# A change to a kernel

A Trainium2 kernel in raw Bass. Each change is traced through the code before it is run; then its result is given, and at the end why.

## The inputs

The reference program's inputs, by name, type and shape:

~~~text
L0_attn_a_hidden_states: float32 [8, 1024, 256]
L0_attn_a_mu_x: float32 [256]
L0_attn_a_W_x1: float32 [160, 256]
L0_attn_a_W_x2: float32 [256, 160]
L0_attn_a_x_bias: float32 [5, 256]
L0_attn_a_W_r: float32 [128, 256]
L0_attn_a_W_k: float32 [128, 256]
L0_attn_a_W_v: float32 [256, 256]
L0_attn_a_W_g: float32 [256, 256]
L0_attn_a_A_w: float32 [64, 256]
L0_attn_a_B_w: float32 [128, 64]
L0_attn_a_b_w: float32 [128]
L0_attn_a_bonus: float32 [4, 32]
L0_attn_a_gn_weight: float32 [256]
L0_attn_a_gn_bias: float32 [256]
L0_attn_a_W_o: float32 [256, 256]
L0_attn_b_Wqkv: float32 [256, 768]
L0_attn_b_bqkv: float32 [768]
L0_attn_b_Wout: float32 [256, 256]
L0_attn_b_bout: float32 [256]
L0_ffn_fast_b: float32 [16, 16]
L0_ffn_w_fc: float32 [1024, 256]
L0_ffn_w_proj: float32 [256, 1024]
L0_ffn_u: float32 [1024, 16]
L0_ffn_v: float32 [16, 256]
L0_ffn_gate: float32 []
~~~

## The kernel

This version passes the check below. Parts that the changes do not touch are left out, as marked.

~~~python
import math
from contextlib import ExitStack
import numpy as np
from concourse import mybir
F32 = mybir.dt.float32
F32R = mybir.dt.float32r
ALU = mybir.AluOpType
ACT = mybir.ActivationFunctionType
AX = mybir.AxisListType
P = 128
BATCH, SEQ, DIM = 8, 1024, 256
KT = DIM // P
TOKENS = BATCH * SEQ
TILES = TOKENS // P
BANK = 512
CHUNK = BANK
CT = CHUNK // P
CHUNKS = TOKENS // CHUNK
EPS = 1e-5
HEADS_A, KD, VD, LOWRANK, GATERANK, MIXES = 4, 128, 256, 32, 64, 5
HK, HV = KD // HEADS_A, VD // HEADS_A
SUB = 32
DIAG = 6
TREE = 7
HIDDEN, RANK = 1024, 16
HT = HIDDEN // P
HEADS, HD, GROUP = 16, 16, 4
GROUPS = HEADS // GROUP
QB = SEQ // P
HALVES = SEQ // BANK
MAIN = 3 * HD
BIASROWS = 4 * QB
SHIFTROW = 96
STACK = SHIFTROW + 2
def round12(a):
    m, e = np.frexp(np.asarray(a, np.float64))
    return np.ldexp(np.rint(m * 4096) / 4096, e).astype(np.float32)
def hi_lo(a):
    hi = round12(a)
    return hi, round12(a - hi)
def slopes():
    start = 2 ** (-2 ** (-(math.log2(HEADS) - 3)))
    return np.asarray([start ** i for i in range(HEADS)], dtype=np.float32)
SLOPE_LO = [h for h in range(HEADS) if hi_lo(slopes()[h])[1] != 0]
def constants():
    c = {"c_ident": np.eye(P, dtype=np.float32)}
    s, t = np.arange(P)[:, None] % SUB, np.arange(SUB)[None, :]
    parts = [s == t]
    for level in range(DIAG - 1):
        m = 1 << level
        parts.append((s // (2 * m) == t // (2 * m)) & (s // m % 2 == 0) & (t // m % 2 == 1))
    c["c_mask"] = np.stack(parts, 1).astype(np.float32).reshape(P, DIAG * SUB)
    q = np.arange(SEQ)
    picked = (q[None, :] // P == np.arange(QB)[:, None]).astype(np.float32)
    c["c_qbias"] = np.concatenate([picked * (q % P)] * 2 + [picked] * 2).astype(np.float32)
    i, j = np.arange(QB)[:, None], q[None, :] // P
    sign = np.sign(i - j)
    near = np.arange(P)
    kbias, diag = [], []
    for h, slope in enumerate(slopes().astype(np.float64)):
        a, b = hi_lo(-slope * sign), hi_lo(slope * (sign * (q % P) - P * np.abs(i - j)))
        kbias.append(np.concatenate([a[0], a[1], b[0], b[1]]))
        d = hi_lo(-slope * np.abs(near[:, None] - near[None, :]))
        diag += [d[0]] + [d[1]] * (h in SLOPE_LO)
    c["c_kbias"] = np.stack(kbias)
    c["c_diag"] = np.stack(diag, 1)
    return {k: np.ascontiguousarray(v) for k, v in c.items()}
class Queue:
    def __init__(self, sem):
        self.sem, self.items, self.count, self.reached = sem, [], 0, {}
    def do(self, issue):
        self.items.append([issue, None, 0])
    def wait(self, *tokens):
        for sem, value in tokens:
            if self.reached.get(sem.name, 0) < value:
                self.reached[sem.name] = value
                self.items.append([None, sem, value])
    def mark(self):
        last = self.items[-1]
        if last[1] is None:
            self.count += 1
            last[1], last[2] = self.sem, 1
            self.marked = (self.sem, self.count)
        return self.marked
    def emit(self, engine):
        for issue, sem, value in self.items:
            if issue is None:
                engine.wait_ge(sem, value)
            elif sem is None:
                issue(engine)
            else:
                issue(engine).then_inc(sem, value)
        self.items = []
class Lane:
    def __init__(self, sem):
        self.sem, self.count = sem, 0
    def start(self, queue, out, in_):
        self.count += 16
        queue.items.append([lambda e: e.dma_start(out, in_), self.sem, 16])
        return (self.sem, self.count)
class Slot:
    def __init__(self, buf):
        self.buf, self.read = buf, ()
class Ring:
    def __init__(self, bufs):
        self.slots, self.n = [Slot(b) for b in bufs], 0
    def take(self):
        self.n += 1
        return self.slots[(self.n - 1) % len(self.slots)]
def matmul(pe, out, lhsT, rhs, start=True, stop=True, tile=None):
    if tile is None:
        pe.do(lambda e: e.matmul(out, lhsT, rhs, start=start, stop=stop))
    else:
        pe.do(lambda e: e.matmul(out, lhsT, rhs, start=start, stop=stop, tile_position=tile))
def transpose(pe, out, in_, ident):
    pe.do(lambda e: e.transpose(out, in_, ident))
def activation(act, out, in_, func, bias=0.0, scale=1.0):
    act.do(lambda e: e.activation(out, in_, func, bias=bias, scale=scale))
def copy(q, out, in_):
    q.do(lambda e: e.tensor_copy(out, in_))
def act_copy(act, out, in_):
    act.do(lambda e: e.activation(out, in_, ACT.Copy))
def tensor2(q, out, a, b, op):
    q.do(lambda e: e.tensor_tensor(out, a, b, op))
def scalar2(q, out, in_, s1, s2, op0, op1):
    q.do(lambda e: e.tensor_scalar(out, in_, s1, s2, op0, op1))
def scalar1(q, out, in_, s1, op0):
    q.do(lambda e: e.tensor_scalar(out, in_, s1, None, op0))
def fused(dve, out, in0, scalar, in1, op0, op1):
    dve.do(lambda e: e.scalar_tensor_tensor(out=out, in0=in0, scalar=scalar, in1=in1, op0=op0, op1=op1))
def reduce(dve, out, in_, op, negate=False, absolute=False):
    dve.do(lambda e: e.tensor_reduce(out, in_, axis=AX.X, op=op, negate=negate, apply_absolute_value=absolute))
def memset(q, out, value):
    q.do(lambda e: e.memset(out, value))
def spread(ap, n):
    return ap.unsqueeze(len(ap.shape)).to_broadcast(list(ap.shape) + [n])
def token_tiles(dram):
    return dram.rearrange("b (t p) c -> p (b t) c", p=P)
def words(ap):
    return ap.bitcast(F32)
class Pipeline:
    def __init__(self):
        self.steps = {}
    def together(self, *stages):
        running = [[s[0], s[1], 0, s[2] if len(s) > 2 else 1.0] for s in stages if s is not None]
        while running:
            stage = min(running, key=lambda r: (r[2] + 0.5) / (self.steps.get(r[0], 16) * r[3]))
            if next(stage[1], running) is running:
                self.steps[stage[0]] = max(stage[2], 1)
                running.remove(stage)
            stage[2] += 1
class Core:
    def __init__(self, nc, ctx):
        self.nc = nc
        sem = lambda n: ctx.enter_context(nc.semaphore(n))
        self.pe, self.act, self.dve = Queue(sem("pe_done")), Queue(sem("act_done")), Queue(sem("dve_done"))
        self.pool, self.sp = Queue(sem("pool_done")), Queue(sem("sp_done"))
        self.banks = ctx.enter_context(nc.psum_tensor("banks", [P, 8, BANK], F32))
    def run(self):
        with self.nc.Block() as block:
            block.sync(self.sp.emit)
            block.tensor(self.pe.emit)
            block.scalar(self.act.emit)
            block.vector(self.dve.emit)
            block.gpsimd(self.pool.emit)
class Normalizer:
    def __init__(self, core, sb, name, tiles):
        self.core, self.tiles = core, tiles
        self.stats = sb(f"{name}_stats", [P, tiles, 6])
        self.mean_var = sb(f"{name}_mean_var", [P, tiles, 2])
        self.rstd = sb(f"{name}_rstd", [P, tiles])
        self.minus_half = sb(f"{name}_minus_half", [P, tiles])
        memset(core.pool, self.minus_half[:, :], -0.5)
        self.ready = core.pool.mark()
        self.applied = ()
    def statistics(self, x, arrived):
        dve, pool = self.core.dve, self.core.pool
        dve.wait(*arrived, *self.applied)
        for i in range(self.tiles):
            dve.do(lambda e, i=i: e.bn_stats(self.stats[:, i, :], x[:, i, :]))
        dve.wait(dve.mark())
        for i in range(self.tiles):
            dve.do(lambda e, i=i: e.bn_aggr(self.mean_var[:, i, :], self.stats[:, i, :]))
        pool.wait(self.ready, dve.mark())
        scalar1(pool, self.rstd[:, :], self.mean_var[:, :, 1], EPS, ALU.add)
        pool.wait(pool.mark())
        tensor2(pool, self.rstd[:, :], self.rstd[:, :], self.minus_half[:, :], ALU.pow)
        return pool.mark()
    def scale(self, out, x, i):
        scalar2(self.core.dve, out, x[:, i, :], self.mean_var[:, i, 0:1], self.rstd[:, i:i + 1],
                ALU.subtract, ALU.mult)
def recurrent_mixer(core, x_in, x_out, d):
    nc, pe, act, dve, pool, sp, banks = core.nc, core.pe, core.act, core.dve, core.pool, core.sp, core.banks
    with ExitStack() as ctx:
        sb = lambda n, s, dt=F32: ctx.enter_context(nc.sbuf_tensor("a_" + n, s, dt))
        lane = lambda n: Lane(ctx.enter_context(nc.semaphore("a_" + n)))
        C2 = 2 * SUB
        X_BUFS = 5
        ident, mask = sb("ident", [P, P]), sb("mask", [P, DIAG * SUB])
# ... lines 200 to 207 left out
        xs = [sb(f"x{i}", [P, CT, DIM]) for i in range(X_BUFS)]
# ... lines 209 to 225 left out
        diag = sb("diag", [P, HEADS_A, SUB])
        pair = Ring([sb(f"pair{i}", [P, HEADS_A, P]) for i in range(2)])
# ... lines 228 to 232 left out
        sums, rstd, half = sb("sums", [P, CT * HEADS_A]), sb("rstd", [P, CT * HEADS_A]), sb("half", [P, CT * HEADS_A])
        weights = lane("weights")
        loads, stores = [lane(f"load{i}") for i in range(X_BUFS)], [lane(f"store{i}") for i in range(X_BUFS)]
# ... lines 236 to 240 left out
        done = {}
        got = lambda what, c: done.get((what, c), ())
        def load_x(c):
            if c < CHUNKS:
                sp.wait(*got("stored", c - X_BUFS))
                done["x", c] = (loads[c % X_BUFS].start(sp, xs[c % X_BUFS][:, :, :],
                                                        token_tiles(x_in)[:, c * CT:(c + 1) * CT, :]),)
# ... lines 248 to 262 left out
        loaded = weights.start(sp, gn_b[:, :], d["gn_bias"].partition_broadcast(P))
# ... lines 264 to 271 left out
        for e in (pe, act, dve, pool):
            e.wait(loaded, zeroed)
        bank = lambda i: banks[:, i, :]
        front, back = Ring([bank(0), bank(1)]), Ring([bank(2), bank(3)])
# ... lines 276 to 328 left out
            def mix_in(n):
                s = mix.take()
                for kt in range(KT):
                    b = front.take()
                    pe.wait(z_done, *b.read)
                    matmul(pe, b.buf, w_x2[:, n, kt * P:(kt + 1) * P], z[:, n * LOWRANK // P, :])
                    dve.wait(pe.mark(), *s.read)
                    fused(dve, s.buf[:, kt, :], b.buf, x_bias[:, n, kt:kt + 1], delta[:, kt, :], ALU.add, ALU.mult)
                    b.read = (dve.mark(),)
                pool.wait(dve.mark())
                tensor2(pool, s.buf[:, :, :], s.buf[:, :, :], xt[:, :, 1:], ALU.add)
                return s, pool.mark()
            def project(w, s, mixed, rows=P):
                b = front.take()
                pe.wait(mixed, *b.read)
                for kt in range(KT):
                    matmul(pe, b.buf[0:rows, :], w[:, kt, :], s.buf[:, kt, :], kt == 0, kt == KT - 1)
                s.read = (pe.mark(),)
                return b, pe.mark()
# ... lines 348 to 403 left out
        def recur(c):
# ... lines 405 to 436 left out
            def pair_products(i):
# ... lines 438 to 470 left out
                products.read = (dve.mark(), act.mark())
                act.wait(turned, *keys.read)
                act_copy(act, keys.buf[:, :], b.buf[:, 0:P])
                b.read = (act.mark(),)
# ... lines 475 to 529 left out
        def finish(c):
# ... lines 531 to 573 left out
            for i in range(CT):
                b = back.take()
                pe.wait(turned, *b.read)
                for kt in range(KT):
                    matmul(pe, b.buf[:, 0:DIM], o_t[:, kt, i * P:(i + 1) * P], w_o[:, kt, :], kt == 0, kt == KT - 1)
# ... lines 579 to 585 left out
            done["stored", c] = (stores[c % X_BUFS].start(sp, token_tiles(x_out)[:, c * CT:(c + 1) * CT, :], x[:, :, :]),)
# ... lines 587 to 594 left out
def feed_forward(core, x_in, x_out, d, tag):
    nc, pe, act, dve, pool, sp, banks = core.nc, core.pe, core.act, core.dve, core.pool, core.sp, core.banks
    with ExitStack() as ctx:
        sb = lambda n, s, dt=F32: ctx.enter_context(nc.sbuf_tensor(f"{tag}_{n}", s, dt))
        lane = lambda n: Lane(ctx.enter_context(nc.semaphore(f"{tag}_{n}")))
        COPIES = 3
        ROWS = COPIES * SUB
        ident = sb("ident", [P, P])
# ... lines 603 to 617 left out
        X_BUFS = 4
        xs = [sb(f"x{i}", [P, CT, DIM]) for i in range(X_BUFS)]
# ... lines 620 to 631 left out
        weights = lane("weights")
# ... lines 633 to 638 left out
        loaded = weights.start(sp, gate[:, :], d["gate"].to_broadcast([P, 1]))
# ... lines 640 to 643 left out
        for e in (pe, act, dve, pool):
            e.wait(loaded, zeroed)
        def ternary(w, rows, cols, scale, out_t):
            reduce(dve, scale[:, 0:rows], w[:, :, :], ALU.add, absolute=True)
# ... lines 648 to 686 left out
        for kt in range(KT):
# ... lines 688 to 699 left out
        for kt in range(KT):
            b = front.take()
            dve.wait(*( () if kt == 0 else (pe.mark(),)))
            scalar1(dve, diagonal[:, :], ident[:, :], scale_proj[:, kt:kt + 1], ALU.mult)
            pe.wait(dve.mark(), *b.read)
# ... lines 705 to 710 left out
        done = {}
        got = lambda what, c: done.get((what, c), ())
        loads, stores = [lane(f"load{i}") for i in range(X_BUFS)], [lane(f"store{i}") for i in range(X_BUFS)]
        def load_x(c):
            if c < CHUNKS:
                sp.wait(*got("stored", c - X_BUFS))
                done["x", c] = (loads[c % X_BUFS].start(sp, xs[c % X_BUFS][:, :, :],
                                                        token_tiles(x_in)[:, c * CT:(c + 1) * CT, :]),)
# ... lines 719 to 801 left out
            done["stored", c] = (stores[c % X_BUFS].start(sp, token_tiles(x_out)[:, c * CT:(c + 1) * CT, :], x[:, :, :]),)
# ... lines 803 to 805 left out
        for c in range(-1, CHUNKS):
            pipeline.together(("down", down(c)) if c >= 0 else None, ("up", up(c + 1)) if c + 1 < CHUNKS else None)
        for s in stores:
            sp.wait((s.sem, s.count))
        core.run()
def attention(core, x_in, x_out, d):
    nc, pe, act, dve, pool, sp, banks = core.nc, core.pe, core.act, core.dve, core.pool, core.sp, core.banks
    with ExitStack() as ctx:
        sb = lambda n, s, dt=F32: ctx.enter_context(nc.sbuf_tensor("b_" + n, s, dt))
        lane = lambda n: Lane(ctx.enter_context(nc.semaphore("b_" + n)))
        GW = GROUP * HD
        VW = HD + 1
        SLOT = P // GROUP
        ident, ident_r = sb("ident", [P, P]), sb("ident_r", [P, P], F32R)
        tables = sb("tables", [P, HEADS + len(SLOPE_LO), P], F32R)
        w_qk = sb("w_qk", [P, KT, GROUPS, 2 * GW])
        w_v, w_out = sb("w_v", [P, KT, DIM]), sb("w_out", [P, KT, DIM])
        b_qk, scale_qk = sb("b_qk", [P, GROUPS]), sb("scale_qk", [P, 1])
        b_v, b_out = sb("b_v", [P, DIM]), sb("b_out", [P, DIM])
        SETS = 3
        q_stack = sb("q_stack", [STACK, SETS * GROUP, SEQ], F32R)
        k_stack = sb("k_stack", [STACK, SETS * GROUP, SEQ], F32R)
        X_BUFS = 2
        AHEAD = 1.3
        xs = [sb(f"x{i}", [P, QB, DIM]) for i in range(X_BUFS)]
        xn = Ring([sb(f"xn{i}", [P, DIM]) for i in range(2)])
        xn_ts = [sb(f"xn_t{i}", [P, KT, SEQ]) for i in range(2)]
        qk = Ring([sb("qk", [P, BANK])])
        qk_hi, qk_lo = sb("qk_hi", [P, SEQ], F32R), sb("qk_lo", [P, SEQ], F32R)
        vs = [sb(f"v{i}", [P, QB, HEADS, VW]) for i in range(2)]
        half_max = sb("half_max", [P, GROUP * QB, HALVES])
        row_max = sb("row_max", [P, 2, GROUP * QB])
        shift = sb("shift", [2 * GROUP * QB, P], F32R)
        p_t = Ring([sb(f"p_t{i}", [P, 2, BANK]) for i in range(3)])
        pv = sb("pv", [P, BANK])
        recip = sb("recip", [P, CT * GROUP])
        att = sb("att", [P, QB, DIM])
        att_t = Ring([sb(f"att_t{i}", [P, KT, P]) for i in range(2)])
        shift_dram = [nc.dram_tensor(f"b_shift_dram{i}", (2, GROUP, SEQ), F32R, kind="Internal").ap() for i in range(2)]
        scores = Ring([banks[:, 0:2, :], banks[:, 2:4, :]])
        values = Slot(banks[:, 4, :])
        misc = Ring([banks[:, i, :] for i in (5, 6, 7)])
        norm = Normalizer(core, sb, "norm", QB)
        weights, tables_lane = lane("weights"), lane("tables")
        memset(pool, words(q_stack[:, :, :]), 0.0)
        memset(dve, words(k_stack[:, :, :]), 0.0)
        dve.wait(dve.mark())
        memset(dve, words(k_stack[SHIFTROW:STACK, :, :]), 1.0)
        pool.wait(pool.mark(), dve.mark())
        for s in range(SETS * GROUP):
            tables_lane.start(pool, q_stack[MAIN:MAIN + BIASROWS, s, :], d["c_qbias"])
        tables_lane.start(pool, tables[:, :, :], d["c_diag"])
        k_bias = nc.dram_tensor("b_k_bias", (HEADS, BIASROWS, SEQ), F32R, kind="Internal").ap()
        cast = tables_lane.start(pool, k_bias, d["c_kbias"])
        weights.start(sp, ident[:, :], d["c_ident"])
        for kt in range(KT):
            rows = d["Wqkv"][kt * P:(kt + 1) * P, :]
            for part in range(2):
                weights.start(sp, w_qk[:, kt, :, part * GW:(part + 1) * GW],
                              rows[:, part * DIM:(part + 1) * DIM].rearrange("p (g n) -> p g n", g=GROUPS))
            weights.start(sp, w_v[:, kt, :], rows[:, 2 * DIM:3 * DIM])
        weights.start(sp, w_out[:, :, :], d["Wout"].rearrange("(k p) n -> p k n", p=P))
        for g in range(GROUPS):
            for part in range(2):
                lo = part * DIM + g * GW
                weights.start(sp, b_qk[part * GW:(part + 1) * GW, g:g + 1],
                              d["bqkv"][lo:lo + GW].rearrange("(p a) -> p a", a=1))
        weights.start(sp, b_v[:, :], d["bqkv"][2 * DIM:3 * DIM].partition_broadcast(P))
        loaded = weights.start(sp, b_out[:, :], d["bout"].partition_broadcast(P))
        memset(dve, scale_qk[0:GW, :], HD ** -0.5)
        memset(dve, scale_qk[GW:P, :], 1.0)
        for v in vs:
            memset(dve, v[:, :, :, HD:VW], 1.0)
        filled = pool.mark()
        memset(dve, values.buf, 0.0)
        for e in (pe, act, dve, pool, sp):
            e.wait(loaded, cast, filled, dve.mark())
        copy(dve, ident_r[:, :], ident[:, :])
        pe.wait(dve.mark())
        done = {}
        got = lambda what, g: done.get((what, g), ())
        stack_lane = [lane(f"stack{i}") for i in range(SETS)]
        shift_out, shift_in = lane("shift_out"), [lane(f"shift_in{i}") for i in range(2)]
        loads, stores = [lane(f"load{i}") for i in range(X_BUFS)], [lane(f"store{i}") for i in range(X_BUFS)]
        def load_x(b):
            if b < BATCH:
                sp.wait(*got("stored", b - X_BUFS))
                done["x", b] = (loads[b % X_BUFS].start(sp, xs[b % X_BUFS][:, :, :],
                                                        token_tiles(x_in)[:, b * QB:(b + 1) * QB, :]),)
        def table(h):
            at = h + sum(other < h for other in SLOPE_LO)
            return [tables[:, at + i, :] for i in range(1 + (h in SLOPE_LO))]
        def add_block_bias(out, h):
            parts = table(h)
            for n, t in enumerate(parts):
                matmul(pe, out, ident_r[:, :], t, False, n == len(parts) - 1)
        def normalize(b):
            x, xn_t = xs[b % X_BUFS], xn_ts[b % 2]
            rstd_done = norm.statistics(x, got("x", b))
            dve.wait(rstd_done)
            yield
            for i in range(0, QB, 2):
                scaled = []
                for j in range(2):
                    s = xn.take()
                    dve.wait(*s.read)
                    norm.scale(s.buf[:, :], x, i + j)
                    scaled.append((s, dve.mark()))
                yield
                m = misc.take()
                pe.wait(*m.read)
                for j, (s, done_scaling) in enumerate(scaled):
                    pe.wait(done_scaling)
                    for kt in range(KT):
                        at = (kt * 2 + j) * P
                        transpose(pe, m.buf[:, at:at + P], s.buf[:, kt * P:(kt + 1) * P], ident[:, :])
                    s.read = (pe.mark(),)
                act.wait(pe.mark(), *got("projected", b - 2), *got("v_made", b - 2))
                act_copy(act, xn_t[:, :, i * P:(i + 2) * P], m.buf.rearrange("p (k n) -> p k n", k=KT))
                m.read = (act.mark(),)
                yield
            norm.applied = (dve.mark(),)
            done["xn", b] = (act.mark(),)
        def make_values(b):
            xn_t, v = xn_ts[b % 2], vs[b % 2]
            by_head = lambda ap: ap.rearrange("p (h n) -> p h n", n=HD)
            pe.wait(*got("xn", b))
            for i in range(QB):
                m = misc.take()
                pe.wait(*m.read)
                for kt in range(KT):
                    matmul(pe, m.buf[:, 0:DIM], xn_t[:, kt, i * P:(i + 1) * P], w_v[:, kt, :],
                           kt == 0, kt == KT - 1)
                dve.wait(pe.mark(), *got("scored", (b - 1) * GROUPS - 1))
                tensor2(dve, v[:, i, :, 0:HD], by_head(m.buf[:, 0:DIM]), by_head(b_v[:, :]), ALU.add)
                m.read = (dve.mark(),)
                yield
            done["v_made", b] = (pe.mark(), dve.mark())
        def make_stacks(g):
            b, hg, slot0 = g // GROUPS, g % GROUPS, g % SETS * GROUP
            xn_t = xn_ts[b % 2]
            pe.wait(*got("xn", b))
            for half in range(HALVES):
                m, s, cols = misc.take(), qk.take(), slice(half * BANK, (half + 1) * BANK)
                pe.wait(*m.read)
                for kt in range(KT):
                    matmul(pe, m.buf, w_qk[:, kt, hg, :], xn_t[:, kt, cols], kt == 0, kt == KT - 1)
                dve.wait(pe.mark(), *s.read)
                scalar2(dve, s.buf[:, :], m.buf, b_qk[:, hg:hg + 1], scale_qk[:, 0:1], ALU.add, ALU.mult)
                m.read = (dve.mark(),)
                act.wait(dve.mark(), *got("stacked", g - 1))
                act_copy(act, qk_hi[:, cols], s.buf[:, :])
                pool.wait(act.mark(), *got("stacked", g - 1))
                tensor2(pool, qk_lo[:, cols], s.buf[:, :], qk_hi[:, cols].bitcast(F32), ALU.subtract)
                s.read = (pool.mark(),)
                yield
            done["qk", g] = (pe.mark(),)
            if hg == GROUPS - 1:
                done["projected", b] = (pe.mark(),)
            sp.wait(act.mark(), pool.mark(), *got("scored", g - SETS))
            for i in range(GROUP):
                s, rows_q = slot0 + i, slice(i * HD, (i + 1) * HD)
                rows_k = slice(GW + i * HD, GW + (i + 1) * HD)
                for at, (qpart, kpart) in enumerate(((qk_hi, qk_hi), (qk_hi, qk_lo), (qk_lo, qk_hi))):
                    to = slice(at * HD, (at + 1) * HD)
                    stack_lane[g % SETS].start(sp, words(q_stack[to, s, :]), words(qpart[rows_q, :]))
                    stack_lane[g % SETS].start(sp, words(k_stack[to, s, :]), words(kpart[rows_k, :]))
                stacked = stack_lane[g % SETS].start(sp, words(k_stack[MAIN:MAIN + BIASROWS, s, :]), words(k_bias[hg * GROUP + i]))
            done["stacked", g] = (stacked,)
        def find_maxima(g):
            hg, slot0 = g % GROUPS, g % SETS * GROUP
            pe.wait(*got("stacked", g))
            for i in range(GROUP):
                for qb in range(QB):
                    s = slot0 + i
                    for half in range(HALVES):
                        m = misc.take()
                        pe.wait(*m.read)
                        here = qb // CT == half
                        matmul(pe, m.buf, q_stack[0:SHIFTROW, s, qb * P:(qb + 1) * P],
                               k_stack[0:SHIFTROW, s, half * BANK:(half + 1) * BANK], True, not here)
                        if here:
                            at = qb % CT * P
                            add_block_bias(m.buf[:, at:at + P], hg * GROUP + i)
                        dve.wait(pe.mark(), *got("max", g - 1))
                        reduce(dve, half_max[:, i * QB + qb, half:half + 1], m.buf, ALU.max, negate=True)
                        m.read = (dve.mark(),)
                    yield
            dve.wait(dve.mark(), *got("turned", g - 1))
            reduce(dve, row_max[:, 0, :], half_max[:, :, :], ALU.min)
            done["max", g] = (dve.mark(),)
            dve.wait(dve.mark())
            copy(dve, row_max[:, 1, :], row_max[:, 0, :])
            m = misc.take()
            pe.wait(dve.mark(), *m.read)
            rows = 2 * GROUP * QB
            transpose(pe, m.buf[0:rows, 0:P], row_max[:, :, :].rearrange("p a n -> p (a n)"), ident[:, :])
            done["turned", g] = (pe.mark(),)
            act.wait(pe.mark(), *got("shift_out", g - 1))
            act_copy(act, shift[:, :], m.buf[0:rows, 0:P])
            dve.wait(act.mark())
            lo = slice(rows // 2, rows)
            tensor2(dve, shift[lo, :], m.buf[lo, 0:P], shift[lo, :].bitcast(F32), ALU.subtract)
            m.read = (dve.mark(),)
            sp.wait(dve.mark(), *got("shift_in", g - 2))
            out = shift_out.start(sp, words(shift_dram[g % 2].rearrange("a h (b n) -> (a h b) n", n=P)), words(shift[:, :]))
            done["shift_out", g] = (out,)
            sp.wait(out)
            done["shift_in", g] = (shift_in[g % 2].start(sp, words(q_stack[SHIFTROW:STACK, slot0:slot0 + GROUP, :]), words(shift_dram[g % 2])),)
        def attend(g):
            b, hg, slot0 = g // GROUPS, g % GROUPS, g % SETS * GROUP
            v = vs[b % 2]
            pe.wait(*got("shift_in", g), *got("v_made", b))
            for half in range(HALVES):
                qcols, pending = slice(half * BANK, (half + 1) * BANK), []
                def weigh(kb, halves_of_group):
                    if kb == 0:
                        pe.wait(*values.read)
                    for slot, exped in halves_of_group:
                        pe.wait(exped)
                    for i in range(GROUP):
                        slot = halves_of_group[i // 2][0]
                        matmul(pe, values.buf[i * SLOT:i * SLOT + VW, :], v[:, kb, hg * GROUP + i, :],
                               slot.buf[:, i % 2, :], kb == 0, kb == QB - 1, tile=(0, i * SLOT))
                    for slot, _ in halves_of_group:
                        slot.read = (pe.mark(),)
                for kb in range(QB):
                    made = []
                    for pair in range(2):
                        sc = scores.take()
                        pe.wait(*sc.read)
                        for j in range(2):
                            i = pair * 2 + j
                            here = kb // CT == half
                            matmul(pe, sc.buf[:, j, :], k_stack[0:STACK, slot0 + i, kb * P:(kb + 1) * P],
                                   q_stack[0:STACK, slot0 + i, qcols], True, not here)
                            if here:
                                at = kb % CT * P
                                add_block_bias(sc.buf[:, j, at:at + P], hg * GROUP + i)
                        if pair == 0 and pending:
                            scored = pe.mark()
                            weigh(*pending.pop())
                        else:
                            scored = pe.mark()
                        s = p_t.take()
                        act.wait(scored, *s.read)
                        activation(act, s.buf[:, :, :], sc.buf, ACT.Exp)
                        sc.read = (act.mark(),)
                        made.append((s, act.mark()))
                        yield
                    pending.append((kb, made))
                weigh(*pending.pop())
                if half == HALVES - 1:
                    done["scored", g] = (pe.mark(),)
                act.wait(pe.mark(), *got("pv_read", 0))
                act_copy(act, pv[:, :], values.buf)
                values.read = (act.mark(),)
                m = misc.take()
                pe.wait(act.mark(), *m.read)
                for i in range(CT):
                    transpose(pe, m.buf[:, i * P:(i + 1) * P], pv[:, i * P:(i + 1) * P], ident[:, :])
                done["pv_read", 0] = (pe.mark(),)
                slots = m.buf.rearrange("p (t h n) -> p t h n", t=CT, h=GROUP)
                dve.wait(pe.mark(), *got("att_read", b - 1), *got("normalized", 0))
                dve.do(lambda e, slots=slots: e.reciprocal(recip[:, :].rearrange("p (t h) -> p t h", t=CT), slots[:, :, :, HD]))
                dve.wait(dve.mark())
                tensor2(dve, att[:, half * CT:(half + 1) * CT, hg * GW:(hg + 1) * GW].rearrange("p t (h n) -> p t h n", n=HD),
                        slots[:, :, :, 0:HD], spread(recip[:, :].rearrange("p (t h) -> p t h", t=CT), HD), ALU.mult)
                m.read = done["normalized", 0] = (dve.mark(),)
                yield
            if hg == GROUPS - 1:
                pe.wait(dve.mark())
                turned = []
                for i in range(QB + 1):
                    if i < QB:
                        m, t = misc.take(), att_t.take()
                        pe.wait(*m.read)
                        for kt in range(KT):
                            transpose(pe, m.buf[:, kt * P:(kt + 1) * P], att[:, i, kt * P:(kt + 1) * P], ident[:, :])
                        act.wait(pe.mark(), *t.read)
                        act_copy(act, t.buf[:, :, :], m.buf[:, 0:DIM].rearrange("p (k n) -> p k n", k=KT))
                        m.read = (act.mark(),)
                        done["att_read", b] = (pe.mark(),)
                        turned.append((t, act.mark()))
                        if i == 0:
                            continue
                    t, copied = turned[i - 1]
                    m = misc.take()
                    pe.wait(copied, *m.read)
                    for kt in range(KT):
                        matmul(pe, m.buf[:, 0:DIM], t.buf[:, kt, :], w_out[:, kt, :], kt == 0, kt == KT - 1)
                    t.read = (pe.mark(),)
                    tile = xs[b % X_BUFS][:, i - 1, :]
                    dve.wait(pe.mark())
                    tensor2(dve, tile, tile, m.buf[:, 0:DIM], ALU.add)
                    m.read = (dve.mark(),)
                    pool.wait(dve.mark())
                    tensor2(pool, tile, tile, b_out[:, :], ALU.add)
                    yield
                sp.wait(pool.mark())
                done["stored", b] = (stores[b % X_BUFS].start(sp, token_tiles(x_out)[:, b * QB:(b + 1) * QB, :],
                                                              xs[b % X_BUFS][:, :, :]),)
        load_x(0)
        groups = BATCH * GROUPS
        pipeline = Pipeline()
        for g in range(1 - GROUPS, groups):
            b, last = (g - 1) // GROUPS + 1, g % GROUPS == GROUPS - 1
            if g % GROUPS == 0:
                load_x(b + 1)
            pipeline.together(
                (f"attend{last}", attend(g)) if g >= 0 else None,
                ("maxima", find_maxima(g + 1), AHEAD) if 0 <= g + 1 < groups else None,
                ("stacks", make_stacks(g + 2), 3 * AHEAD) if 0 <= g + 2 < groups else None,
                ("values", make_values(b)) if last and b < BATCH else None,
                ("normalize", normalize(b)) if g % GROUPS == 1 and b < BATCH else None)
        for s in stores:
            sp.wait((s.sem, s.count))
        core.run()
def build(nc, d, out):
    with ExitStack() as ctx:
        core = Core(nc, ctx)
        between = [nc.dram_tensor(f"x{i}", (BATCH, SEQ, DIM), F32, kind="Internal").ap() for i in range(3)]
        recurrent_mixer(core, d["hidden_states"], between[0], d)
        feed_forward(core, between[0], between[1], d, "ffn1")
        attention(core, between[1], between[2], d)
        feed_forward(core, between[2], out, d, "ffn2")
BY_PARTITION = ("mu_x", "x_bias")
TRANSPOSED = ("W_x1", "W_x2", "W_r", "W_k", "W_v", "W_g", "A_w", "B_w", "W_o", "fast_b")
def lay_out(name, a):
    a = np.asarray(a)
    if name in TRANSPOSED:
        a = a.T
    if name in BY_PARTITION:
        a = np.moveaxis(a.reshape(a.shape[:-1] + (-1, P)), -1, 0)
    return np.ascontiguousarray(a.reshape(1, 1) if a.ndim == 0 else a)
def kernel(**inputs):
# ... lines 1142 to 1145 left out
    for name, a in list(inputs.items()) + list(constants().items()):
# ... lines 1147 to 1149 left out
        d[short] = nc.dram_tensor(short, a.shape, mybir.dt.from_np(a.dtype), kind="ExternalInput").ap()
    out = nc.dram_tensor("out", (BATCH, SEQ, DIM), F32, kind="ExternalOutput").ap()
# ... lines 1152 to 1154 left out
~~~

## The check

Each version is built for the chip and then run in the instruction-level simulator with its race detector on. The run must end, and the outputs must be finite and agree with the reference within bounds. A version can fail by a data race, a semaphore race, a deadlock, NaN or inf, wrong values, a read of memory that it has not written, or a refusal by the build. The simulator fills memory that was never written with NaN and refuses most reads of bytes that still belong to an earlier tile.

## Change 1, to the kernel above

~~~diff
--- before.py
+++ after.py
@@ -3,6 +3,7 @@
 import numpy as np
 from concourse import mybir
 F32 = mybir.dt.float32
+BF16 = mybir.dt.bfloat16
 F32R = mybir.dt.float32r
 ALU = mybir.AluOpType
 ACT = mybir.ActivationFunctionType
@@ -32,16 +33,23 @@
 BIASROWS = 4 * QB
 SHIFTROW = 96
 STACK = SHIFTROW + 2
-def round12(a):
+def rounded(a, bits):
     m, e = np.frexp(np.asarray(a, np.float64))
-    return np.ldexp(np.rint(m * 4096) / 4096, e).astype(np.float32)
+    return np.ldexp(np.rint(m * 2 ** bits) / 2 ** bits, e).astype(np.float32)
 def hi_lo(a):
-    hi = round12(a)
-    return hi, round12(a - hi)
+    hi = rounded(a, 12)
+    return hi, rounded(a - hi, 12)
+def thirds(a):
+    parts = [rounded(a, 8)]
+    while len(parts) < 3 and np.any(parts[0] != a):
+        parts.append(rounded(a - sum(p.astype(np.float64) for p in parts), 8))
+    return parts
 def slopes():
     start = 2 ** (-2 ** (-(math.log2(HEADS) - 3)))
     return np.asarray([start ** i for i in range(HEADS)], dtype=np.float32)
-SLOPE_LO = [h for h in range(HEADS) if hi_lo(slopes()[h])[1] != 0]
+def block_bias(h):
+    near = np.arange(P)
+    return thirds(-float(slopes()[h]) * np.abs(near[:, None] - near[None, :]))
 def constants():
     c = {"c_ident": np.eye(P, dtype=np.float32)}
     s, t = np.arange(P)[:, None] % SUB, np.arange(SUB)[None, :]
@@ -52,18 +60,18 @@
     c["c_mask"] = np.stack(parts, 1).astype(np.float32).reshape(P, DIAG * SUB)
     q = np.arange(SEQ)
     picked = (q[None, :] // P == np.arange(QB)[:, None]).astype(np.float32)
-    c["c_qbias"] = np.concatenate([picked * (q % P)] * 2 + [picked] * 2).astype(np.float32)
+    c["c_qrows"] = np.concatenate([picked * (q % P)] * 2 + [picked] * 2 +
+                                  [np.zeros((SHIFTROW - MAIN - BIASROWS, SEQ))]).astype(np.float32)
+    c["c_krows"] = np.repeat([0.0, 1.0], [SHIFTROW - MAIN - BIASROWS, STACK - SHIFTROW])[:, None] \
+        .repeat(SEQ, 1).astype(np.float32)
     i, j = np.arange(QB)[:, None], q[None, :] // P
     sign = np.sign(i - j)
-    near = np.arange(P)
-    kbias, diag = [], []
-    for h, slope in enumerate(slopes().astype(np.float64)):
+    kbias = []
+    for slope in slopes().astype(np.float64):
         a, b = hi_lo(-slope * sign), hi_lo(slope * (sign * (q % P) - P * np.abs(i - j)))
         kbias.append(np.concatenate([a[0], a[1], b[0], b[1]]))
-        d = hi_lo(-slope * np.abs(near[:, None] - near[None, :]))
-        diag += [d[0]] + [d[1]] * (h in SLOPE_LO)
     c["c_kbias"] = np.stack(kbias)
-    c["c_diag"] = np.stack(diag, 1)
+    c["c_block"] = np.stack([part for h in range(HEADS) for part in block_bias(h)], 1)
     return {k: np.ascontiguousarray(v) for k, v in c.items()}
 class Queue:
     def __init__(self, sem):
@@ -816,8 +824,9 @@
         GW = GROUP * HD
         VW = HD + 1
         SLOT = P // GROUP
-        ident, ident_r = sb("ident", [P, P]), sb("ident_r", [P, P], F32R)
-        tables = sb("tables", [P, HEADS + len(SLOPE_LO), P], F32R)
+        ident, ident_b = sb("ident", [P, P]), sb("ident_b", [P, P], BF16)
+        first_table = np.cumsum([0] + [len(block_bias(h)) for h in range(HEADS)]).tolist()
+        tables = sb("tables", [P, first_table[-1], P], BF16)
         w_qk = sb("w_qk", [P, KT, GROUPS, 2 * GW])
         w_v, w_out = sb("w_v", [P, KT, DIM]), sb("w_out", [P, KT, DIM])
         b_qk, scale_qk = sb("b_qk", [P, GROUPS]), sb("scale_qk", [P, 1])
@@ -836,7 +845,7 @@
         half_max = sb("half_max", [P, GROUP * QB, HALVES])
         row_max = sb("row_max", [P, 2, GROUP * QB])
         shift = sb("shift", [2 * GROUP * QB, P], F32R)
-        p_t = Ring([sb(f"p_t{i}", [P, 2, BANK]) for i in range(3)])
+        p_t = Ring([sb(f"p_t{i}", [P, 2, BANK]) for i in range(4)])
         pv = sb("pv", [P, BANK])
         recip = sb("recip", [P, CT * GROUP])
         att = sb("att", [P, QB, DIM])
@@ -847,16 +856,12 @@
         misc = Ring([banks[:, i, :] for i in (5, 6, 7)])
         norm = Normalizer(core, sb, "norm", QB)
         weights, tables_lane = lane("weights"), lane("tables")
-        memset(pool, words(q_stack[:, :, :]), 0.0)
-        memset(dve, words(k_stack[:, :, :]), 0.0)
-        dve.wait(dve.mark())
-        memset(dve, words(k_stack[SHIFTROW:STACK, :, :]), 1.0)
-        pool.wait(pool.mark(), dve.mark())
-        for s in range(SETS * GROUP):
-            tables_lane.start(pool, q_stack[MAIN:MAIN + BIASROWS, s, :], d["c_qbias"])
-        tables_lane.start(pool, tables[:, :, :], d["c_diag"])
         k_bias = nc.dram_tensor("b_k_bias", (HEADS, BIASROWS, SEQ), F32R, kind="Internal").ap()
-        cast = tables_lane.start(pool, k_bias, d["c_kbias"])
+        bias_cast = tables_lane.start(pool, k_bias, d["c_kbias"])
+        every_slot = lambda ap: ap.unsqueeze(1).to_broadcast([ap.shape[0], SETS * GROUP, SEQ])
+        tables_lane.start(pool, q_stack[MAIN:SHIFTROW, :, :], every_slot(d["c_qrows"]))
+        tables_lane.start(pool, k_stack[MAIN + BIASROWS:STACK, :, :], every_slot(d["c_krows"]))
+        tables_cast = tables_lane.start(pool, tables[:, :, :], d["c_block"])
         weights.start(sp, ident[:, :], d["c_ident"])
         for kt in range(KT):
             rows = d["Wqkv"][kt * P:(kt + 1) * P, :]
@@ -878,9 +883,9 @@
             memset(dve, v[:, :, :, HD:VW], 1.0)
         filled = pool.mark()
         memset(dve, values.buf, 0.0)
-        for e in (pe, act, dve, pool, sp):
-            e.wait(loaded, cast, filled, dve.mark())
-        copy(dve, ident_r[:, :], ident[:, :])
+        for e in (pe, act, dve, pool):
+            e.wait(loaded, filled, dve.mark())
+        copy(dve, ident_b[:, :], ident[:, :])
         pe.wait(dve.mark())
         done = {}
         got = lambda what, g: done.get((what, g), ())
@@ -892,13 +897,9 @@
                 sp.wait(*got("stored", b - X_BUFS))
                 done["x", b] = (loads[b % X_BUFS].start(sp, xs[b % X_BUFS][:, :, :],
                                                         token_tiles(x_in)[:, b * QB:(b + 1) * QB, :]),)
-        def table(h):
-            at = h + sum(other < h for other in SLOPE_LO)
-            return [tables[:, at + i, :] for i in range(1 + (h in SLOPE_LO))]
         def add_block_bias(out, h):
-            parts = table(h)
-            for n, t in enumerate(parts):
-                matmul(pe, out, ident_r[:, :], t, False, n == len(parts) - 1)
+            for n in range(first_table[h], first_table[h + 1]):
+                matmul(pe, out, ident_b[:, :], tables[:, n, :], False, n == first_table[h + 1] - 1)
         def normalize(b):
             x, xn_t = xs[b % X_BUFS], xn_ts[b % 2]
             rstd_done = norm.statistics(x, got("x", b))
@@ -936,7 +937,7 @@
                 for kt in range(KT):
                     matmul(pe, m.buf[:, 0:DIM], xn_t[:, kt, i * P:(i + 1) * P], w_v[:, kt, :],
                            kt == 0, kt == KT - 1)
-                dve.wait(pe.mark(), *got("scored", (b - 1) * GROUPS - 1))
+                dve.wait(pe.mark(), *got("weighed", (b - 1) * GROUPS - 1))
                 tensor2(dve, v[:, i, :, 0:HD], by_head(m.buf[:, 0:DIM]), by_head(b_v[:, :]), ALU.add)
                 m.read = (dve.mark(),)
                 yield
@@ -962,7 +963,7 @@
             done["qk", g] = (pe.mark(),)
             if hg == GROUPS - 1:
                 done["projected", b] = (pe.mark(),)
-            sp.wait(act.mark(), pool.mark(), *got("scored", g - SETS))
+            sp.wait(bias_cast, act.mark(), pool.mark(), *got("scored", g - SETS))
             for i in range(GROUP):
                 s, rows_q = slot0 + i, slice(i * HD, (i + 1) * HD)
                 rows_k = slice(GW + i * HD, GW + (i + 1) * HD)
@@ -974,7 +975,7 @@
             done["stacked", g] = (stacked,)
         def find_maxima(g):
             hg, slot0 = g % GROUPS, g % SETS * GROUP
-            pe.wait(*got("stacked", g))
+            pe.wait(tables_cast, *got("stacked", g))
             for i in range(GROUP):
                 for qb in range(QB):
                     s = slot0 + i
@@ -1012,26 +1013,85 @@
             done["shift_out", g] = (out,)
             sp.wait(out)
             done["shift_in", g] = (shift_in[g % 2].start(sp, words(q_stack[SHIFTROW:STACK, slot0:slot0 + GROUP, :]), words(shift_dram[g % 2])),)
+        weighing, tails = [], []
+        def weigh():
+            g, half, kb, made = weighing.pop(0)
+            hg, v = g % GROUPS, vs[g // GROUPS % 2]
+            if kb == 0:
+                pe.wait(*values.read)
+            pe.wait(*(exponentials for _, exponentials in made))
+            for i in range(GROUP):
+                slot = made[i // 2][0]
+                matmul(pe, values.buf[i * SLOT:i * SLOT + VW, :], v[:, kb, hg * GROUP + i, :],
+                       slot.buf[:, i % 2, :], kb == 0, kb == QB - 1, tile=(0, i * SLOT))
+            for slot, _ in made:
+                slot.read = (pe.mark(),)
+            if kb == QB - 1:
+                done["weighed", g] = (pe.mark(),)
+                act.wait(pe.mark(), *got("pv_read", 0))
+                act_copy(act, pv[:, :], values.buf)
+                values.read = (act.mark(),)
+                tails.append(conclude(g, half, act.mark()))
+        def advance_tail():
+            if tails and next(tails[0], tails) is tails:
+                tails.pop(0)
+        def conclude(g, half, copied):
+            b, hg = g // GROUPS, g % GROUPS
+            m = misc.take()
+            pe.wait(copied, *m.read)
+            for i in range(CT):
+                transpose(pe, m.buf[:, i * P:(i + 1) * P], pv[:, i * P:(i + 1) * P], ident[:, :])
+            done["pv_read", 0] = (pe.mark(),)
+            slots = m.buf.rearrange("p (t h n) -> p t h n", t=CT, h=GROUP)
+            dve.wait(pe.mark(), *got("att_read", b - 1), *got("normalized", 0))
+            dve.do(lambda e: e.reciprocal(recip[:, :].rearrange("p (t h) -> p t h", t=CT), slots[:, :, :, HD]))
+            dve.wait(dve.mark())
+            tensor2(dve, att[:, half * CT:(half + 1) * CT, hg * GW:(hg + 1) * GW].rearrange("p t (h n) -> p t h n", n=HD),
+                    slots[:, :, :, 0:HD], spread(recip[:, :].rearrange("p (t h) -> p t h", t=CT), HD), ALU.mult)
+            m.read = done["normalized", 0] = (dve.mark(),)
+            yield
+            if (hg, half) != (GROUPS - 1, HALVES - 1):
+                return
+            pe.wait(*done["normalized", 0])
+            turned = []
+            for i in range(QB + 1):
+                if i < QB:
+                    m, t = misc.take(), att_t.take()
+                    pe.wait(*m.read)
+                    for kt in range(KT):
+                        transpose(pe, m.buf[:, kt * P:(kt + 1) * P], att[:, i, kt * P:(kt + 1) * P], ident[:, :])
+                    act.wait(pe.mark(), *t.read)
+                    act_copy(act, t.buf[:, :, :], m.buf[:, 0:DIM].rearrange("p (k n) -> p k n", k=KT))
+                    m.read = (act.mark(),)
+                    done["att_read", b] = (pe.mark(),)
+                    turned.append((t, act.mark()))
+                    if i == 0:
+                        continue
+                t, copied = turned[i - 1]
+                m = misc.take()
+                pe.wait(copied, *m.read)
+                for kt in range(KT):
+                    matmul(pe, m.buf[:, 0:DIM], t.buf[:, kt, :], w_out[:, kt, :], kt == 0, kt == KT - 1)
+                t.read = (pe.mark(),)
+                tile = xs[b % X_BUFS][:, i - 1, :]
+                dve.wait(pe.mark())
+                tensor2(dve, tile, tile, m.buf[:, 0:DIM], ALU.add)
+                m.read = (dve.mark(),)
+                pool.wait(dve.mark())
+                tensor2(pool, tile, tile, b_out[:, :], ALU.add)
+                yield
+            sp.wait(pool.mark())
+            done["stored", b] = (stores[b % X_BUFS].start(sp, token_tiles(x_out)[:, b * QB:(b + 1) * QB, :],
+                                                          xs[b % X_BUFS][:, :, :]),)
+            load_x(b + 2)
         def attend(g):
             b, hg, slot0 = g // GROUPS, g % GROUPS, g % SETS * GROUP
-            v = vs[b % 2]
             pe.wait(*got("shift_in", g), *got("v_made", b))
             for half in range(HALVES):
-                qcols, pending = slice(half * BANK, (half + 1) * BANK), []
-                def weigh(kb, halves_of_group):
-                    if kb == 0:
-                        pe.wait(*values.read)
-                    for slot, exped in halves_of_group:
-                        pe.wait(exped)
-                    for i in range(GROUP):
-                        slot = halves_of_group[i // 2][0]
-                        matmul(pe, values.buf[i * SLOT:i * SLOT + VW, :], v[:, kb, hg * GROUP + i, :],
-                               slot.buf[:, i % 2, :], kb == 0, kb == QB - 1, tile=(0, i * SLOT))
-                    for slot, _ in halves_of_group:
-                        slot.read = (pe.mark(),)
+                qcols = slice(half * BANK, (half + 1) * BANK)
                 for kb in range(QB):
                     made = []
-                    for pair in range(2):
+                    for pair in range(GROUP // 2):
                         sc = scores.take()
                         pe.wait(*sc.read)
                         for j in range(2):
@@ -1042,82 +1102,34 @@
                             if here:
                                 at = kb % CT * P
                                 add_block_bias(sc.buf[:, j, at:at + P], hg * GROUP + i)
-                        if pair == 0 and pending:
-                            scored = pe.mark()
-                            weigh(*pending.pop())
-                        else:
-                            scored = pe.mark()
                         s = p_t.take()
-                        act.wait(scored, *s.read)
+                        act.wait(pe.mark(), *s.read)
                         activation(act, s.buf[:, :, :], sc.buf, ACT.Exp)
                         sc.read = (act.mark(),)
                         made.append((s, act.mark()))
-                        yield
-                    pending.append((kb, made))
-                weigh(*pending.pop())
-                if half == HALVES - 1:
-                    done["scored", g] = (pe.mark(),)
-                act.wait(pe.mark(), *got("pv_read", 0))
-                act_copy(act, pv[:, :], values.buf)
-                values.read = (act.mark(),)
-                m = misc.take()
-                pe.wait(act.mark(), *m.read)
-                for i in range(CT):
-                    transpose(pe, m.buf[:, i * P:(i + 1) * P], pv[:, i * P:(i + 1) * P], ident[:, :])
-                done["pv_read", 0] = (pe.mark(),)
-                slots = m.buf.rearrange("p (t h n) -> p t h n", t=CT, h=GROUP)
-                dve.wait(pe.mark(), *got("att_read", b - 1), *got("normalized", 0))
-                dve.do(lambda e, slots=slots: e.reciprocal(recip[:, :].rearrange("p (t h) -> p t h", t=CT), slots[:, :, :, HD]))
-                dve.wait(dve.mark())
-                tensor2(dve, att[:, half * CT:(half + 1) * CT, hg * GW:(hg + 1) * GW].rearrange("p t (h n) -> p t h n", n=HD),
-                        slots[:, :, :, 0:HD], spread(recip[:, :].rearrange("p (t h) -> p t h", t=CT), HD), ALU.mult)
-                m.read = done["normalized", 0] = (dve.mark(),)
-                yield
-            if hg == GROUPS - 1:
-                pe.wait(dve.mark())
-                turned = []
-                for i in range(QB + 1):
-                    if i < QB:
-                        m, t = misc.take(), att_t.take()
-                        pe.wait(*m.read)
-                        for kt in range(KT):
-                            transpose(pe, m.buf[:, kt * P:(kt + 1) * P], att[:, i, kt * P:(kt + 1) * P], ident[:, :])
-                        act.wait(pe.mark(), *t.read)
-                        act_copy(act, t.buf[:, :, :], m.buf[:, 0:DIM].rearrange("p (k n) -> p k n", k=KT))
-                        m.read = (act.mark(),)
-                        done["att_read", b] = (pe.mark(),)
-                        turned.append((t, act.mark()))
-                        if i == 0:
-                            continue
-                    t, copied = turned[i - 1]
-                    m = misc.take()
-                    pe.wait(copied, *m.read)
-                    for kt in range(KT):
-                        matmul(pe, m.buf[:, 0:DIM], t.buf[:, kt, :], w_out[:, kt, :], kt == 0, kt == KT - 1)
-                    t.read = (pe.mark(),)
-                    tile = xs[b % X_BUFS][:, i - 1, :]
-                    dve.wait(pe.mark())
-                    tensor2(dve, tile, tile, m.buf[:, 0:DIM], ALU.add)
-                    m.read = (dve.mark(),)
-                    pool.wait(dve.mark())
-                    tensor2(pool, tile, tile, b_out[:, :], ALU.add)
+                        if pair == 0:
+                            yield
+                    if weighing:
+                        weigh()
+                    weighing.append((g, half, kb, made))
                     yield
-                sp.wait(pool.mark())
-                done["stored", b] = (stores[b % X_BUFS].start(sp, token_tiles(x_out)[:, b * QB:(b + 1) * QB, :],
-                                                              xs[b % X_BUFS][:, :, :]),)
+                    advance_tail()
+            done["scored", g] = (pe.mark(),)
         load_x(0)
+        load_x(1)
         groups = BATCH * GROUPS
         pipeline = Pipeline()
         for g in range(1 - GROUPS, groups):
             b, last = (g - 1) // GROUPS + 1, g % GROUPS == GROUPS - 1
-            if g % GROUPS == 0:
-                load_x(b + 1)
             pipeline.together(
-                (f"attend{last}", attend(g)) if g >= 0 else None,
+                ("attend", attend(g)) if g >= 0 else None,
                 ("maxima", find_maxima(g + 1), AHEAD) if 0 <= g + 1 < groups else None,
                 ("stacks", make_stacks(g + 2), 3 * AHEAD) if 0 <= g + 2 < groups else None,
                 ("values", make_values(b)) if last and b < BATCH else None,
                 ("normalize", normalize(b)) if g % GROUPS == 1 and b < BATCH else None)
+        weigh()
+        while tails:
+            advance_tail()
         for s in stores:
             sp.wait((s.sem, s.count))
         core.run()
~~~

### Trace

1. Hunks in order.
 - `BF16`; `round12` becomes `rounded(a, bits)`; new `thirds` and `block_bias`; `SLOPE_LO` goes.
 - Constants: `c_qbias` becomes `c_qrows`, `c_krows` is new, `c_diag` becomes `c_block`.
 - SBUF: `ident_r` becomes `ident_b`, `tables` becomes bf16, `p_t` goes from 3 to 4 buffers.
 - Setup: the `q_stack`/`k_stack` memsets go; four pool DMAs on `tables_lane`, with tokens `bias_cast` and `tables_cast`; SP leaves the setup wait.
 - `add_block_bias` uses `first_table`; `make_values` waits "weighed"; `make_stacks` waits `bias_cast`; `find_maxima` waits `tables_cast`.
 - `weigh`, `conclude` and `advance_tail` move out of `attend`; `load_x` moves; a drain follows the loop.

2. Tables. Odd-indexed slopes are powers of two; a power times at most 127 fits 8 bits, so one part. The other eight give three parts each: 8 + 24 = 32 tables. `c_block` is [128, 32, 128] and `tables` matches. Each part has 8 significant bits, so the bf16 cast is exact, and three parts carry about 24 bits. The bf16 matmul has both operands bf16 and writes fp32 PSUM with `start=False`, after the F32R matmul with `start=True` in the same bank. `stop` falls on `n == first_table[h + 1] - 1`. Values hold.

3. Space per partition: `tables` 24·512 = 12288 becomes 32·256 = 8192; `ident_b` saves 256; `p_t` adds 4096. Net is 256 bytes less.

4. Who writes each stack row now? MAIN = 48, MAIN+BIASROWS = 80, STACK = 98. `q_stack` rows 0–47 come from the stack DMAs, 48–95 from `c_qrows` (32 + 16 rows), 96–97 from `shift_in`. `k_stack` rows 0–47 and 48–79 come from the stack DMAs, 80–97 from `c_krows` (16 zeros, 2 ones). `find_maxima` reads 0:96 after `pe.wait(tables_cast, *got("stacked", g))`; `attend` reads 0:98 after `shift_in`. Every row has a writer, and the pool and SP writers touch disjoint rows. The zero-step broadcast is on the source only, and a casting DMA from Pool is the permitted kind.

5. Does `filled = pool.mark()` still mean anything? The last pool item is a DMA whose semaphore is set, so `mark` returns the older token, the `minus_half` memset. The setup memsets it formerly covered are gone, and the DMA rows are covered by `tables_cast` for PE. Nothing lost there.

6. Semaphore values of `tables_lane`. `bias_cast = tables_lane.start(pool, k_bias, d["c_kbias"])` returns (sem, 16). Directly after it on the pool queue come the `c_qrows` DMA (32), `c_krows` (48) and `tables_cast` (64). No `pool.wait` stands between these starts, so all four can be in flight on one semaphore.
 The former code waited on `cast`, the last start, at the full total. `tables_cast` at 64 is still such a total. `bias_cast` at 16 is not.

7. Can `sp.wait(bias_cast, ...)` be met by other increments? Under the Trainium skill's page on DMA, each of a DMA's 16 engines posts its own +1, and two DMAs in flight on one semaphore can fill the count of the earlier one with the later one's early completions; it asks for one semaphore per in-flight slot. Completion order is likewise not guaranteed by sharing an issuing queue. So 16 can be reached by a mix from `c_kbias`, `c_qrows`, `c_krows` and `c_block`.

8. Does something else order the first use? Stacks(0) runs at g = -2. SP's wait there is `sp.wait(bias_cast, act.mark(), pool.mark(), *got("scored", g - SETS))`, with "scored" empty. The act mark follows DVE and PE work that waited for `loaded`, `filled` and the DVE mark; none waits for `tables_lane`. The pool mark is for `qk_lo`, an engine instruction after the DMAs in issue order, which says nothing of their completion. The first wait for 64 is PE's in maxima(0) at g = -1, later, and itself behind "stacked" 0. SP then reads `words(k_bias[hg * GROUP + i])`, the DRAM written by the first DMA. The ambiguous wait is the only guard. This is a fault: a wait that different increments can meet, with a possible early read of `k_bias` behind it.

9. SP's other lost waits. Dropping `loaded` leaves `load_x(0)`, `load_x(1)` into untouched `xs`, and stack DMAs guarded by the act and pool marks on `qk_hi`/`qk_lo`. `weights` is waited for only at its total. That place is sound.

10. `p_t` with 4 slots: kb = 0 takes slots 0, 1; kb = 1 takes 2, 3, then `weigh()` handles kb = 0 and sets `slot.read`; kb = 2 takes 0, 1 again with `act.wait(pe.mark(), *s.read)`. Across halves the lag stays one kb because `weighing` persists. The last one is weighed after the loop.

11. `values` and `pv`. The weigh for kb = 7 copies to `pv` and sets `values.read`; the next kb = 0 weigh waits for it. The (3, 1) tail is appended in attend(4) at half 0, kb 0 and needs 10 advances, ending at half 1, kb 1. The (4, 0) tail is appended at half 1, kb 0, after "pv_read" of (3, 1) was set by the first advance; it starts at kb 2. The (4, 1) copy comes in attend(5), after that read. `tails` is first-in first-out, so "att_read" of batch 0 is final before (4, 0) writes `att`.

12. `load_x(b + 2)`: for b = 0 it is issued in attend(4), after `done["stored", 0]`; normalize(2) is at g = 5, so "x" 2 exists. make_values(2) at g = 7 needs "weighed" 3, set in attend(4). "scored" g is marked after the final score matmuls, which were themselves marked. Each wait names a token already issued, so no cycle arises.

13. Weighing: the restructured pipeline holds. The one fault is `bias_cast`, a partial count on a lane with three more DMAs unwaited. It is met in stacks(0), on every schedule, since the increments are unordered by construction. The forecast is a semaphore race; the remaining doubt is whether the detector treats one queue's DMA increments as ordered.

Verdict before the run: it fails with a semaphore race (chance of passing: 17 in 100).

### Result

The version failed with a semaphore race.

~~~text
SemaphoreRace: SP (I-19180) waits for semaphore $126 b_tables >= 16, which can be met by Pool (I-42751) (incremented it to 16) and also by Pool (I-42754) (incremented it to 64): on hardware the wait may pass after either.
~~~

## Trying a fix

Steps 6 to 8 hold this fault: SP's `b_tables >= 16` is the `bias_cast` wait, and Pool's increments to 16 and 64 are the `k_bias` and `tables` DMAs. The repair gives `bias_cast` a semaphore of its own; no other printed wait uses a partial lane count.

~~~diff
--- before.py
+++ after.py
@@ -858,5 +858,5 @@
         weights, tables_lane = lane("weights"), lane("tables")
         k_bias = nc.dram_tensor("b_k_bias", (HEADS, BIASROWS, SEQ), F32R, kind="Internal").ap()
-        bias_cast = tables_lane.start(pool, k_bias, d["c_kbias"])
+        bias_cast = lane("bias_cast").start(pool, k_bias, d["c_kbias"])
         every_slot = lambda ap: ap.unsqueeze(1).to_broadcast([ap.shape[0], SETS * GROUP, SEQ])
         tables_lane.start(pool, q_stack[MAIN:SHIFTROW, :, :], every_slot(d["c_qrows"]))
~~~

The new lane carries one DMA, so 16 on it is its full total and means that `k_bias` has landed. `tables_lane` now carries three DMAs, and `tables_cast` becomes 48, again the full total, which PE awaits before reading the stacks and tables. One more semaphore is needed; $126 in the message leaves room below 256. SBUF is unchanged. The doubt is a later fault in the restructured pipeline that the first one hid, though its slots and tokens trace sound. Chance of passing: 84 in 100.

The patched version passed the check.

The run confirms that a lane for `bias_cast` alone clears the race and that none was hidden behind it; the patched version was not run on a chip. The patch cures the fault and costs one semaphore, with no added wait and no overlap given up. The forecast's "$126 in the message leaves room below 256" misreads an index: it is no count of the semaphores in use. The build does show that one was free.

## Why change 1 failed

By the Trainium skill's DMA page, increments of several DMAs in flight can together fill a partial count, so a DMA that is waited for alone while later ones on its semaphore may be in flight, ordered neither after the wait nor after the increments that it counts, needs its own semaphore. Before the change, `c_kbias` came last and the wait was for the full total, 14 DMAs or 224.

The result on a chip could be wrong: the wait may pass before `k_bias` has landed, and SP would copy stale DRAM into `k_stack`. That harm was not run.

The trace in hindsight. Steps 6 to 8 decided it, and they hold but for a detail of step 8: `pe.wait(tables_cast, *got("stacked", g))` puts the wait for 64 ahead of the one for "stacked" 0, not behind it. That wait is PE's, in maxima(0) at g = -1, and nothing that SP waits for in stacks(0) follows it, so it does not guard SP's read in either order.

Step 10 holds: the lag does stay one kb across halves, and its slot count recounts. Step 3's net of 256 bytes less recounts as −4096 + 4096 − 512 + 256. Step 11's 10 advances recount as one to the first yield, eight more yields, and the end. The patched version's pass bears out the restructured pipeline in the simulator.

Step 2 is false in "Odd-indexed slopes are powers of two": `slopes` takes `start ** i` with i from 0 and start 2 to the power −0.5, so the even-indexed slopes are the powers of two. Eight slopes are of each kind, so the 32 tables stand.

The result settles the doubt of step 13: the detector does not take the increments of DMAs on one Pool queue as ordered.

To carry over. When a change waits for an early DMA of a lane instead of its last, check whether the increments of the later DMAs on that semaphore are ordered after the wait, or after the increments that it counts; if they are ordered after neither, the partial count does not prove that the early one has landed.
